# A change to a kernel

A Trainium2 kernel in Tile for eight cores. Each change is traced through the code before it is run; then its result is given, and at the end why.

## The inputs

From the reference program:

~~~python
kernel_name = 'mk_conv_attn_hybrid_d2_conv_nhwc384_r4_f24f1f'
~~~

The reference program's inputs, by name, type and shape, before any split over the cores:

~~~text
x: bfloat16 [32, 16, 16, 96]
L0_conv_w_qkv: bfloat16 [96, 288]
L0_conv_b_qkv: bfloat16 [288]
L0_conv_w_proj: bfloat16 [96, 96]
L0_conv_b_proj: bfloat16 [96]
L1_attn_qkv_w: bfloat16 [96, 288]
L1_attn_qkv_b: bfloat16 [288]
L1_attn_proj_w: bfloat16 [96, 96]
L1_attn_proj_b: bfloat16 [96]
L1_attn_lambda_k1: bfloat16 [12, 8]
L1_attn_lambda_v1: bfloat16 [12, 8]
L1_attn_lambda_k2: bfloat16 [12, 8]
L1_attn_lambda_v2: bfloat16 [12, 8]
L1_ffn_gate_w: bfloat16 [96, 4]
L1_ffn_gate_b: bfloat16 [4]
L1_ffn_w1: bfloat16 [4, 96, 384]
L1_ffn_b1: bfloat16 [4, 384]
L1_ffn_w2: bfloat16 [4, 384, 96]
L1_ffn_b2: bfloat16 [4, 96]
~~~

## The kernel

This version passes the check below.

~~~python
import math
from contextlib import ExitStack
import numpy as np
import ml_dtypes
import concourse.bass as bass
import concourse.tile as tile
from concourse import mybir
from concourse.libnrt import ArmIdentity
from concourse.kernels.custom_comms.operand import get_peer_info
F32 = mybir.dt.float32
BF16 = mybir.dt.bfloat16
I32 = mybir.dt.int32
AF = mybir.ActivationFunctionType
OP = mybir.AluOpType
AX = mybir.AxisListType
PSUM = bass.MemoryType.PSUM
C = 96
NH = 12
HD = 8
NE = 4
HID = 384
SCALE = HD ** -0.5
LAMBDA_INIT = 0.8 - 0.6 * math.exp(-0.3 * (2 - 1))
_PA = {ArmIdentity(k, n=128).logical: ArmIdentity(k, n=128).pa for k in range(128)}
NCH = 2
T = 512
WARM = (0, 0, 0)
LIMIT = 1e30
ONE2 = 1.0019378662109375
def input_shard_spec():
    return {"x": (("core_a", "core_b", "hbm"), None, None, None)}
def _consts():
    f = np.zeros((128, 96 * 3 + 4 + 24), np.float32)
    i = np.arange(96)
    same = (i[:, None] // HD) == (i[None, :] // HD)
    d = (i[:, None] % HD).astype(np.float64) - (i[None, :] % HD)
    f[:96, 0:96] = np.where(same, np.exp(-(d ** 2) / (2 * 0.5 ** 2)), 0.0)
    f[:96, 96:192] = same
    f[:96, 192:288] = np.where((i[:, None] // 3) == (i[None, :] // 3), -1.0 / 768.0, 0.0)
    for hh in range(4):
        f[:96, 288 + hh] = ((i // HD) % 4) == hh
    f[:24, 292:316] = -np.eye(24)
    b = np.zeros((128, 128 * 3 + 2), np.float32)
    b[:, 0:128] = np.eye(128)
    for im in range(2):
        for w in range(2):
            for r in range(8):
                for u in range(2):
                    for hh in range(2):
                        p = ((im * 16 + w * 8 + r) * 2 + u) * 2 + hh
                        q = ((im * 2 + w) * 2 + u) * 16 + r * 2 + hh
                        b[p, 128 + q] = 1.0
    for w in range(2):
        for j in range(4):
            for rh in range(16):
                b[w * 64 + j * 16 + rh, 256 + j * 32 + w * 16 + rh] = 1.0
    b[0:64, 384] = 1.0
    b[64:128, 385] = 1.0
    return f, b.astype(ml_dtypes.bfloat16)
def kernel(tc, ins, outs):
    nc = tc.nc
    out = outs[0]
    fc_np, bc_np = _consts()
    fc_d = nc.inline_tensor(fc_np, name="fconst")
    bc_d = nc.inline_tensor(bc_np, name="bconst")
    with ExitStack() as es:
        cst = es.enter_context(tc.tile_pool(name="cst", bufs=1))
        wk = es.enter_context(tc.tile_pool(name="wk", bufs=1))
        x_tm = [wk.tile([128, 4, C], BF16, name=f"x_tm{c}") for c in range(NCH)]
        xv = ins["x"].rearrange("(c i) h (w j) d -> c (i h w) (j d)", c=NCH, j=4)
        nc.sync.dma_start(out=x_tm[0][:].rearrange("p j c -> p (j c)"), in_=xv[0])
        nc.scalar.dma_start(out=x_tm[1][:].rearrange("p j c -> p (j c)"), in_=xv[1])
        bc = cst.tile([128, 386], BF16, name="bc")
        nc.sync.dma_start(out=bc[:], in_=bc_d[:, :])
        ident, permx, permo, ind = bc[:, 0:128], bc[:, 128:256], bc[:, 256:384], bc[:, 384:386]
        fc = cst.tile([128, 316], F32, name="fc")
        nc.scalar.dma_start(out=fc[:], in_=fc_d[:, :])
        gmask, bones, ggrp = fc[0:96, 0:96], fc[0:96, 96:192], fc[0:96, 192:288]
        hmask, selm = fc[0:96, 288:292], fc[0:24, 292:316]
        nc.scalar.preload_act_table_set("natural_log_exp_and_others")
        wq0 = cst.tile([96, 288], BF16, name="wq0")
        nc.sync.dma_start(out=wq0[:], in_=ins["L0_conv_w_qkv"][:, :])
        ws = [cst.tile([97, 2, 288], BF16, name=f"ws{c}") for c in range(NCH)]
        for c in range(NCH):
            nc.gpsimd.dma_start(out=ws[c][96:97], in_=ins["L0_conv_b_qkv"][None, None, :].broadcast_to([1, 2, 288]))
        wp0 = cst.tile([97, 96], BF16, name="wp0")
        nc.sync.dma_start(out=wp0[0:96, :], in_=ins["L0_conv_w_proj"][:, :])
        nc.sync.dma_start(out=wp0[96:97, :], in_=ins["L0_conv_b_proj"][None, :])
        lqkv = cst.tile([97, 288], BF16, name="lqkv")
        nc.sync.dma_start(out=lqkv[0:96, :], in_=ins["L1_attn_qkv_w"][:, :])
        nc.sync.dma_start(out=lqkv[96:97, :], in_=ins["L1_attn_qkv_b"][None, :])
        lam = cst.tile([96, 4], BF16, name="lam")
        wp1 = cst.tile([96, 96], BF16, name="wp1")
        t1 = [cst.tile([97, 2, 96], BF16, name=f"t1{c}") for c in range(NCH)]
        gw = cst.tile([97, NE], BF16, name="gw")
        w1 = cst.tile([97, NE, HID], BF16, name="w1")
        w2 = cst.tile([128, NE * 3, C], BF16, name="w2")
        b2blk = cst.tile([16, 4, C], BF16, name="b2blk")
        eps = cst.tile([128, 1], F32, name="eps")
        ones = cst.tile([128, 64], BF16, name="ones")
        vflat = [wk.tile([128, 4 * NH * 18], BF16, name=f"vbd{c}") for c in range(NCH)]
        vbd = [t[:].rearrange("p (g h u e) -> p g h u e", g=4, h=NH, u=2) for t in vflat]
        xn = [wk.tile([97, T], BF16, name=f"xn{c}") for c in range(NCH)]
        oT = [wk.tile([97, 4, 128], BF16, name=f"oT{c}") for c in range(NCH)]
        xaT = [wk.tile([97, 4, 128], BF16, name=f"xaT{c}") for c in range(NCH)]
        xfT = [wk.tile([97, 4, 128], BF16, name=f"xfT{c}") for c in range(NCH)]
        qa = [wk.tile([97, 4, 128], BF16, name=f"qa{c}") for c in range(NCH)]
        nc.vector.memset(eps[:], 1e-5)
        ebase = cst.tile([128, 4, NE], F32, name="ebase")
        nc.vector.memset(ebase[:], math.e)
        wtile = cst.tile([128, 256], BF16, name="wtile")
        nc.vector.memset(wtile[:].bitcast(F32), ONE2)
        def one_row(eng, t):
            eng.memset(t.bitcast(F32), ONE2)
        one_row(nc.vector, ones[:])
        for c in range(NCH):
            one_row(nc.vector, xn[c][96:97, :])
        for c in range(NCH):
            nc.vector.memset(vflat[c][:].bitcast(F32), 0.0)
            for u in range(2):
                nc.vector.memset(vbd[c][u * 64:(u + 1) * 64, :, :, u, 8:9], 1.0)
        for t in (oT[0], xaT[0], oT[1], xaT[1], qa[0], qa[1], xfT[0], xfT[1]):
            one_row(nc.gpsimd, t[96:97].rearrange("p j t -> p (j t)"))
        for k, nme in enumerate(("k1", "v1", "k2", "v2")):
            nc.sync.dma_start(out=lam[:, k:k + 1], in_=ins["L1_attn_lambda_" + nme].rearrange("h (d o) -> (h d) o", o=1))
        nc.sync.dma_start(out=wp1[:], in_=ins["L1_attn_proj_w"][:, :])
        for c in range(NCH):
            nc.gpsimd.dma_start(out=t1[c][96:97], in_=ins["L1_attn_proj_b"][None, None, :].broadcast_to([1, 2, 96]))
        nc.sync.dma_start(out=gw[0:96, :], in_=ins["L1_ffn_gate_w"][:, :])
        nc.sync.dma_start(out=gw[96:97, :], in_=ins["L1_ffn_gate_b"][None, :])
        nc.sync.dma_start(out=w1[0:96, :, :], in_=ins["L1_ffn_w1"].rearrange("e d h -> d e h"))
        nc.gpsimd.dma_start(out=w1[96:97, :, :], in_=ins["L1_ffn_b1"][None, :, :])
        nc.gpsimd.dma_start(out=w2[:], in_=ins["L1_ffn_w2"].rearrange("e h d -> (e h) d").rearrange("(n p) d -> p n d", p=128))
        nc.gpsimd.memset(b2blk[:], 0.0)
        for j in range(4):
            nc.gpsimd.dma_start(out=b2blk[j * 4:(j + 1) * 4, j, :], in_=ins["L1_ffn_b2"][:, :])
        gm = cst.tile([96, 96], F32, name="gm")
        rcs = [wk.tile([128, NH, 2], F32, name=f"rcs{k}") for k in range(4)]
        x2s = [wk.tile([128, 4, C], F32, name=f"x2_{c}") for c in range(NCH)]
        qT = [wk.tile([96, T], BF16, name=f"qT{c}") for c in range(NCH)]
        kT = [wk.tile([96, T], BF16, name=f"kT{c}") for c in range(NCH)]
        qx = [wk.tile([96, 4, T], BF16, name=f"qx{c}") for c in range(NCH)]
        sc = [wk.tile([128, 4, NE], F32, name=f"sc{c}") for c in range(NCH)]
        ge = [wk.tile([128, 4, NE], F32, name=f"ge{c}") for c in range(NCH)]
        gates = [wk.tile([128, 4, NE], F32, name=f"gt{c}") for c in range(NCH)]
        def setup(mm):
            lprod = cst.tile([96, 2], F32, name="lprod")
            nc.gpsimd.tensor_tensor(out=lprod[:], in0=lam[:, 0:4:2], in1=lam[:, 1:4:2], op=OP.mult)
            ps = mm()
            nc.tensor.matmul(ps[0:96, 0:2], lhsT=bones, rhs=lprod[:], start=True, stop=True)
            lexp = cst.tile([96, 2], F32, name="lexp")
            nc.scalar.activation(lexp[:], ps[0:96, 0:2], AF.Exp)
            lsc = cst.tile([96, 1], F32, name="lsc")
            nc.gpsimd.tensor_tensor(out=lsc[:], in0=lexp[:, 0:1], in1=lexp[:, 1:2], op=OP.subtract)
            nc.gpsimd.tensor_scalar(out=lsc[:], in0=lsc[:], scalar1=-SCALE, scalar2=SCALE * (1.0 - LAMBDA_INIT), op0=OP.mult, op1=OP.add)
            nc.gpsimd.tensor_scalar(out=gm[:], in0=gmask, scalar1=lsc[:, 0:1], scalar2=None, op0=OP.mult)
        def layernorm(xp, c, nm, xT, mm, sl):
            st = wk.tile([128, 4, 6], F32, name=f"{nm}st{c}{sl}")
            mv = wk.tile([128, 4, 2], F32, name=f"{nm}mv{c}{sl}")
            src = [xp[j // 2][:, (j % 2) * 96:(j % 2 + 1) * 96] for j in range(4)]
            for j in range(4):
                nc.vector.bn_stats(st[:, j, :], src[j])
            for j in range(4):
                nc.vector.bn_aggr(mv[:, j, :], st[:, j, :])
            yield
            rs = wk.tile([128, 4], F32, name=f"{nm}rs{c}{sl}")
            nc.scalar.activation(rs[:], mv[:, :, 1], AF.Ln, bias=eps[:, 0:1])
            nc.scalar.activation(rs[:], rs[:], AF.Exp, scale=-0.5)
            yield
            nb = wk.tile([128, 2], F32, name=f"{nm}nb{c}{sl}")
            nc.vector.scalar_tensor_tensor(out=nb[:], in0=mv[:, 2:4, 0], scalar=-1.0, in1=rs[:, 2:4], op0=OP.mult, op1=OP.mult)
            xh = [wk.tile([128, C], BF16, name=f"{nm}xh{c}{j}{sl}") for j in range(4)]
            pt = [mm(BF16) for _ in range(2)]
            for j in (0, 2, 1, 3):
                if j < 2:
                    nc.vector.tensor_scalar(out=xh[j][:], in0=src[j], scalar1=mv[:, j, 0:1], scalar2=rs[:, j:j + 1],
                                            op0=OP.subtract, op1=OP.mult)
                else:
                    nc.scalar.activation(xh[j][:], src[j], AF.Identity, bias=nb[:, j - 2:j - 1], scale=rs[:, j:j + 1])
            for j in range(4):
                nc.tensor.transpose(pt[j // 2][0:96, (j % 2) * 128:(j % 2 + 1) * 128], xh[j][:], ident)
            yield
            for half in range(2):
                o_ = xT[0:96, half * 2:half * 2 + 2, :].rearrange("p j t -> p (j t)")
                if half == 0:
                    nc.vector.tensor_copy(out=o_, in_=pt[half][0:96, 0:256])
                else:
                    nc.scalar.copy(out=o_, in_=pt[half][0:96, 0:256])
            yield
        def prep(c, mm):
            x = x_tm[c]
            xsq = wk.tile([128, 4, C], BF16, name=f"xsq{c}")
            nc.scalar.activation(xsq[:], x[:], AF.Square)
            pst = mm()
            for j in range(4):
                nc.tensor.matmul(pst[0:96, 0:2], lhsT=x[:, j, :], rhs=ind, start=(j == 0), stop=(j == 3))
            for j in range(4):
                nc.tensor.matmul(pst[0:96, 2:4], lhsT=xsq[:, j, :], rhs=ind, start=(j == 0), stop=(j == 3))
            sst = wk.tile([96, 4], F32, name=f"sst{c}")
            nc.vector.tensor_copy(out=sst[:], in_=pst[0:96, 0:4])
            yield
            pt = mm(BF16)
            for j in range(4):
                nc.tensor.transpose(pt[0:96, j * 128:(j + 1) * 128], x[:, j, :], permx)
            yield
            pg = pst[0:96, 8:12]
            nc.tensor.matmul(pg, lhsT=ggrp, rhs=sst[:], start=True, stop=True)
            gg = wk.tile([96, 4], F32, name=f"gg{c}")
            nc.vector.tensor_copy(out=gg[:], in_=pg)
            msq = wk.tile([96, 2], F32, name=f"msq{c}")
            nc.vector.tensor_tensor(out=msq[:], in0=gg[:, 0:2], in1=gg[:, 0:2], op=OP.mult)
            gv = wk.tile([96, 2], F32, name=f"gv{c}")
            nc.vector.scalar_tensor_tensor(out=gv[:], in0=gg[:, 2:4], scalar=-1.0, in1=msq[:], op0=OP.mult, op1=OP.subtract)
            nc.vector.tensor_scalar(out=gv[:], in0=gv[:], scalar1=0.0, scalar2=1e-5, op0=OP.max, op1=OP.add)
            yield
            grs = wk.tile([96, 2], F32, name=f"grs{c}")
            ptv = pt[0:96, 0:512].rearrange("q (j i v h) -> q i v j h", j=4, i=2, v=4)
            xo = [xn[c][0:96, i * 256:(i + 1) * 256].rearrange("q (v j h) -> q v j h", v=4, j=4) for i in range(2)]
            nc.scalar.activation(xo[0], ptv[:, 0], AF.Identity, bias=gg[:, 0:1])
            nc.scalar.activation(grs[:], gv[:], AF.Ln)
            nc.scalar.activation(grs[:], grs[:], AF.Exp, scale=-0.5)
            nc.scalar.activation(xo[1], ptv[:, 1], AF.Identity, bias=gg[:, 1:2])
            yield
            for i in range(2):
                nc.vector.tensor_scalar(out=ws[c][0:96, i, :], in0=wq0[:], scalar1=grs[:, i:i + 1], scalar2=None, op0=OP.mult)
            yield
            pq, pk, pv = mm(), mm(), mm()
            for i in range(2):
                nc.tensor.matmul(pq[0:96, i * 256:(i + 1) * 256], lhsT=ws[c][:, i, 0:96], rhs=xn[c][:, i * 256:(i + 1) * 256], start=True, stop=True)
            for i in range(2):
                nc.tensor.matmul(pk[0:96, i * 256:(i + 1) * 256], lhsT=ws[c][:, i, 96:192], rhs=xn[c][:, i * 256:(i + 1) * 256], start=True, stop=True)
            for i in range(2):
                for w in range(2):
                    nc.tensor.matmul(pv[:, (i * 2 + w) * 96:(i * 2 + w + 1) * 96], lhsT=xn[c][:, i * 256 + w * 128:i * 256 + (w + 1) * 128],
                                     rhs=ws[c][:, i, 192:288], start=True, stop=True)
            yield
            nc.scalar.activation(qT[c][:], pq[0:96, :], AF.Copy, scale=SCALE)
            nc.scalar.copy(out=kT[c][:], in_=pk[0:96, :])
            yield
            for hh in range(4):
                nc.vector.tensor_scalar(out=qx[c][:, hh, :], in0=qT[c][:], scalar1=hmask[:, hh:hh + 1], scalar2=None, op0=OP.mult)
            yield
            for u in range(2):
                o_ = vbd[c][u * 64:(u + 1) * 64, :, :, u, 0:8]
                i_ = pv[u * 64:(u + 1) * 64, 0:384].rearrange("p (g h d) -> p g h d", g=4, h=NH)
                nc.vector.tensor_copy(out=o_, in_=i_)
            yield
        def win(i, fn):
            for w in range(2):
                for u in range(2):
                    fn(u, w, i * 256 + (w * 2 + u) * 64)
        def rowmax(c, i, mm):
            kx = wk.tile([96, 4, 256], BF16, name=f"kx{c}{i}")
            for hh in range(4):
                nc.vector.tensor_scalar(out=kx[:, hh, :], in0=kT[c][:, i * 256:(i + 1) * 256], scalar1=hmask[:, hh:hh + 1], scalar2=None, op0=OP.mult)
            mrow = wk.tile([24, 24, 128], BF16, name=f"mrow{c}{i}")
            mx = wk.tile([128, 3, 8], BF16, name=f"mx{c}{i}")
            for g in range(3):
                s = mm()
                win(i, lambda u, w, t0: nc.tensor.matmul(
                    s[u * 64:(u + 1) * 64, w * 256:(w + 1) * 256], lhsT=qT[c][g * 32:(g + 1) * 32, t0:t0 + 64],
                    rhs=kx[g * 32:(g + 1) * 32, :, t0 - i * 256:t0 - i * 256 + 64], start=True, stop=True))
                nc.vector.tensor_reduce(mx[:, g, :], s[:].rearrange("p (h s) -> p h s", s=64), axis=AX.X, op=OP.max)
            pm = mm(BF16)
            nc.tensor.transpose(pm[0:24, 0:128], mx[:].rearrange("p g h -> p (g h)"), ident)
            mT = wk.tile([24, 128], BF16, name=f"mT{c}{i}")
            nc.vector.tensor_copy(out=mT[:], in_=pm[0:24, 0:128])
            for k in range(24):
                nc.vector.tensor_scalar(out=mrow[:, k, :], in0=mT[:], scalar1=selm[:, k:k + 1], scalar2=None, op0=OP.mult)
            return mrow
        def scores(c, i, mm, sl=""):
            mrow = rowmax(c, i, mm) if sl else None
            p = wk.tile([128, 3, 2, 4, 64], BF16, name=f"p{c}{i}{sl}")
            for g in range(3):
                s = mm()
                win(i, lambda u, w, t0: nc.tensor.matmul(
                    s[u * 64:(u + 1) * 64, w * 256:(w + 1) * 256], lhsT=kT[c][g * 32:(g + 1) * 32, t0:t0 + 64],
                    rhs=qx[c][g * 32:(g + 1) * 32, :, t0:t0 + 64], start=True, stop=not sl))
                if sl:
                    for u in range(2):
                        nc.tensor.matmul(s[u * 64:(u + 1) * 64, :], lhsT=ones[0:24, 0:64],
                                         rhs=mrow[:, g * 8:(g + 1) * 8, u * 64:(u + 1) * 64], start=False, stop=True)
                nc.scalar.activation(p[:, g].rearrange("p w h t -> p (w h t)"), s[:], AF.Exp)
            return p
        def values(c, i, p, mm, sl=""):
            po = mm()
            for h in range(NH):
                for w in range(2):
                    nc.tensor.matmul(po[w * 64:(w + 1) * 64, h * 18:h * 18 + 18], lhsT=p[:, h // 4, w, h % 4, :],
                                     rhs=vbd[c][:, i * 2 + w, h, :, :], start=True, stop=True)
            pov = po[:, 0:216].rearrange("p (h u e) -> p h u e", u=2, e=9)
            rc = rcs[c * 2 + i]
            nc.vector.reciprocal(rc[:], pov[:, :, :, 8])
            o = [wk.tile([128, C], BF16, name=f"o{c}{i}{u}{sl}") for u in range(2)]
            for u in range(2):
                nc.vector.tensor_tensor(out=o[u][:].rearrange("p (h d) -> p h d", d=8), in0=pov[:, :, u, 0:8],
                                        in1=rc[:, :, u:u + 1].broadcast_to([128, NH, 8]), op=OP.mult)
            yield
            pt = mm(BF16)
            for u in range(2):
                nc.tensor.transpose(pt[0:96, u * 128:(u + 1) * 128], o[u][:], permo)
            o_ = oT[c][0:96, :, i * 64:(i + 1) * 64].rearrange("q j (r u h) -> q j r u h", u=2, h=2)
            i_ = pt[0:96, 0:256].rearrange("q (u j r h) -> q j r u h", u=2, j=4, h=2)
            nc.vector.tensor_copy(out=o_, in_=i_)
            yield
        def tail(c, mm, sl=""):
            x = x_tm[c]
            def proj(ps, stop):
                for half in range(2):
                    nc.tensor.matmul(ps[half][:, 0:192], lhsT=ident, rhs=x[:, half * 2:half * 2 + 2, :].rearrange("p j c -> p (j c)"), start=True, stop=False)
                    for jj in range(2):
                        nc.tensor.matmul(ps[half][:, jj * 96:(jj + 1) * 96], lhsT=oT[c][:, half * 2 + jj, :], rhs=wp0[:], start=False, stop=stop and jj == 1)
            px1 = [mm(), mm()]
            proj(px1, True)
            xT = xaT[c]
            yield from layernorm(px1, c, "a", xT, mm, sl)
            fk = wk.tile([128, 4, 192], BF16, name=f"fk{c}{sl}")
            pkv = [mm() for _ in range(2)]
            ex = [wk.tile([128, 384], BF16, name=f"ex{c}{half}{sl}") for half in range(2)]
            for half in range(2):
                for jj in range(2):
                    nc.tensor.matmul(pkv[half][:, jj * 192:(jj + 1) * 192], lhsT=xT[:, half * 2 + jj, :], rhs=lqkv[:, 96:288], start=True, stop=True)
                nc.scalar.activation(ex[half][:], pkv[half][:, 0:384], AF.Exp)
            pq = mm()
            nc.tensor.matmul(pq[0:96, :], lhsT=lqkv[:, 0:96], rhs=xT[:].rearrange("p j t -> p (j t)"), start=True, stop=True)
            yield
            for half in range(2):
                nc.vector.tensor_scalar(out=ex[half][:], in0=ex[half][:], scalar1=1.0, scalar2=None, op0=OP.min)
                nc.vector.scalar_tensor_tensor(out=fk[:, half * 2:half * 2 + 2, :].rearrange("p j n -> p (j n)"), in0=pkv[half][:, 0:384],
                                               scalar=0.0, in1=ex[half][:], op0=OP.max, op1=OP.add)
            nc.scalar.copy(out=qa[c][0:96].rearrange("p j t -> p (j t)"), in_=pq[0:96, :])
            px2 = [mm(), mm()]
            proj(px2, False)
            yield
            ag = wk.tile([96, 2, 96], BF16, name=f"ag{c}{sl}")
            pa = [mm() for _ in range(2)]
            for i in range(2):
                for j in range(4):
                    nc.tensor.matmul(pa[i][0:96, 0:96], lhsT=fk[i * 64:(i + 1) * 64, j, 96:192], rhs=fk[i * 64:(i + 1) * 64, j, 0:96],
                                     start=(j == 0), stop=(j == 3))
                nc.vector.tensor_tensor(out=ag[:, i, :], in0=pa[i][0:96, 0:96], in1=gm[:], op=OP.mult)
            yield
            pt1 = mm()
            for i in range(2):
                nc.tensor.matmul(pt1[0:96, i * 96:(i + 1) * 96], lhsT=ag[:, i, :], rhs=wp1[:], start=True, stop=True)
            nc.scalar.copy(out=t1[c][0:96].rearrange("p i n -> p (i n)"), in_=pt1[0:96, 0:192])
            yield
            for j in range(4):
                for i in range(2):
                    nc.tensor.matmul(px2[j // 2][i * 64:(i + 1) * 64, (j % 2) * 96:(j % 2 + 1) * 96], lhsT=qa[c][:, j, i * 64:(i + 1) * 64],
                                     rhs=t1[c][:, i, :], start=False, stop=(j % 2 == 1))
            yield from layernorm(px2, c, "f", xfT[c], mm, sl)
            for half in range(2):
                x2h = x2s[c][:, half * 2:half * 2 + 2, :].rearrange("p j c -> p (j c)")
                if c == 0:
                    nc.scalar.copy(out=x2h, in_=px2[half][:, 0:192])
                else:
                    nc.vector.tensor_copy(out=x2h, in_=px2[half][:, 0:192])
            if c == NCH - 1:
                nc.scalar.preload_act_table_set("gelu_and_others")
            pgt = mm()
            for j in range(4):
                nc.tensor.matmul(pgt[:, j * 4:(j + 1) * 4], lhsT=xfT[c][:, j, :], rhs=gw[:], start=True, stop=True)
            s_, g_ = sc[c], ge[c]
            pg_ = pgt[:, 0:16].rearrange("p (j e) -> p j e", e=NE)
            mx = wk.tile([128, 4, 1], F32, name=f"mxg{c}{sl}")
            nc.vector.tensor_reduce(mx[:], pg_, axis=AX.X, op=OP.max)
            nc.vector.tensor_tensor(out=s_[:], in0=pg_, in1=mx[:].broadcast_to([128, 4, NE]), op=OP.subtract)
            if c == 0:
                nc.scalar.activation(g_[:], s_[:], AF.Exp)
            else:
                nc.gpsimd.tensor_tensor(out=g_[:], in0=ebase[:], in1=s_[:], op=OP.pow)
            yield
        def gate(c, ytile):
            s_, g_ = sc[c], ge[c]
            rank = wk.tile([128, 4, 4], F32, name=f"rank{c}")
            cmp = wk.tile([128, 4, 4, 4], F32, name=f"cmp{c}")
            nc.gpsimd.memset(cmp[:], 0.0)
            for e in range(NE):
                if e > 0:
                    nc.vector.tensor_tensor(out=cmp[:, :, e, 0:e], in0=s_[:, :, 0:e], in1=s_[:, :, e:e + 1].broadcast_to([128, 4, e]), op=OP.is_ge)
                if e < NE - 1:
                    nc.vector.tensor_tensor(out=cmp[:, :, e, e + 1:4], in0=s_[:, :, e + 1:4], in1=s_[:, :, e:e + 1].broadcast_to([128, 4, 3 - e]), op=OP.is_gt)
            nc.vector.tensor_reduce(rank[:], cmp[:], axis=AX.X, op=OP.add)
            gk = wk.tile([128, 4, 4], F32, name=f"gk{c}")
            nc.vector.scalar_tensor_tensor(out=gk[:], in0=rank[:], scalar=2.0, in1=g_[:], op0=OP.is_lt, op1=OP.mult)
            zs = wk.tile([128, 4, 2], F32, name=f"zs{c}")
            nc.vector.tensor_reduce(zs[:, :, 0:1], g_[:], axis=AX.X, op=OP.add)
            nc.vector.tensor_reduce(zs[:, :, 1:2], gk[:], axis=AX.X, op=OP.add)
            den = wk.tile([128, 4, 1], F32, name=f"den{c}")
            nc.vector.scalar_tensor_tensor(out=den[:, :, 0], in0=zs[:, :, 0], scalar=1e-9, in1=zs[:, :, 1], op0=OP.mult, op1=OP.add)
            nc.vector.reciprocal(den[:], den[:])
            nc.vector.tensor_tensor(out=gates[c][:], in0=gk[:], in1=den[:].broadcast_to([128, 4, 4]), op=OP.mult)
            gb = wk.tile([128, 16], BF16, name=f"gb{c}")
            nc.gpsimd.tensor_copy(out=gb[:], in_=gates[c][:].rearrange("p j e -> p (j e)"))
            pgT = ytile(BF16)
            nc.tensor.transpose(pgT[0:16, 0:128], gb[:], ident)
            gT = wk.tile([16, 128], BF16, name=f"gT{c}")
            nc.vector.tensor_copy(out=gT[:], in_=pgT[0:16, 0:128])
            pgb = ytile(F32)
            nc.tensor.matmul(pgb[:, 0:384], lhsT=gT[:], rhs=b2blk[:].rearrange("p j c -> p (j c)"), start=True, stop=True)
            x2 = x2s[c][:].rearrange("p j c -> p (j c)")
            nc.vector.tensor_tensor(out=x2, in0=pgb[:, 0:384], in1=x2, op=OP.add)
        def pools(st, sl=""):
            sm = st.enter_context(tc.tile_pool(name=f"m{sl}", bufs=7, space=PSUM, reuse_waits="tile"))
            def mm(dt=F32):
                return sm.tile([128, 512 if dt == F32 else 1024], dt, name=f"mm{sl}")
            return mm
        ORDERED = {mybir.EngineType.PE, mybir.EngineType.Activation, mybir.EngineType.DVE}
        def step(*gens):
            for g in gens:
                next(g, None)
        def drain(g):
            for _ in g:
                pass
        with ExitStack() as st:
            mm = pools(st)
            wp = st.enter_context(tc.tile_pool(name="wp", bufs=1, space=PSUM))
            wps = wp.tile([128, 256], F32, name="wps")
            st.enter_context(tc.manual_schedule(engines=ORDERED))
            def warm(n):
                for _ in range(n):
                    nc.tensor.matmul(wps[:], lhsT=wtile[:, 0:128], rhs=wtile[:], start=True, stop=True)
            warm(WARM[0])
            A, B = prep(0, mm), prep(1, mm)
            step(A, A, A)
            warm(WARM[1])
            step(B, B)
            step(A)
            step(B)
            step(A, A, B)
            warm(WARM[1])
            step(A, A)
            P, V = {}, {}
            P[0] = scores(0, 0, mm)
            step(B, B)
            step(A)
            step(B)
            P[1] = scores(0, 1, mm)
            step(B)
            V[0] = values(0, 0, P[0], mm)
            step(V[0])
            P[2] = scores(1, 0, mm)
            step(B)
            step(V[0])
            V[1] = values(0, 1, P[1], mm)
            step(V[1])
            P[3] = scores(1, 1, mm)
            step(V[1])
            TA, TB = tail(0, mm), tail(1, mm)
            step(TA)
            setup(mm)
            V[2] = values(1, 0, P[2], mm)
            step(V[2], TA, V[2], TA)
            V[3] = values(1, 1, P[3], mm)
            step(V[3], TA, V[3])
            step(TB)
            good = wk.tile([128, 2, 96], BF16, name="good")
            for k in range(4):
                rf = rcs[k][:].rearrange("p h u -> p (h u)")
                nc.gpsimd.tensor_scalar(out=good[:, 0, k * 24:(k + 1) * 24], in0=rf, scalar1=LIMIT, scalar2=None, op0=OP.is_le)
                nc.gpsimd.tensor_scalar(out=good[:, 1, k * 24:(k + 1) * 24], in0=rf, scalar1=1.0 / LIMIT, scalar2=None, op0=OP.is_ge)
            for k in range(20):
                step(TA)
                warm(WARM[2] if k < 12 else 0)
                step(TB)
                warm(WARM[2] if k < 12 else 0)
                if k == 5:
                    pb = mm()
                    nc.tensor.matmul(pb[0:1, 0:192], lhsT=ones[:, 0:1], rhs=good[:].rearrange("p n k -> p (n k)"), start=True, stop=True)
                    flag = wk.tile([1, 1], I32, name="flag")
                    with nc.allow_low_precision("a flag"):
                        nc.vector.tensor_reduce(flag[:], pb[0:1, 0:192], axis=AX.X, op=OP.min)
        rv = nc.values_load(flag[0:1, 0:1], min_val=0, max_val=128, skip_runtime_bounds_check_because="a count of partitions")
        for c in range(NCH):
            with tc.If(rv < 128), ExitStack() as st:
                mm = pools(st, f"s{c}")
                for i in range(2):
                    drain(values(c, i, scores(c, i, mm, "s"), mm, "s"))
        with tc.If(rv < 128), ExitStack() as st:
            mm = pools(st, "st")
            for c in range(NCH):
                drain(tail(c, mm, "s"))
        recv = wk.tile([128, NCH, 8, 384], BF16, name="recv")
        mine = [wk.tile([128, 4, C], BF16, name=f"mine{c}") for c in range(NCH)]
        with ExitStack() as st:
            big = st.enter_context(tc.tile_pool(name="big", bufs=2, space=PSUM, reuse_waits="tile"))
            yp = st.enter_context(tc.tile_pool(name="yp", bufs=2, space=PSUM, reuse_waits="tile"))
            def ytile(dt):
                return yp.tile([128, 512 if dt == F32 else 1024], dt, name="py")
            st.enter_context(tc.manual_schedule(engines=ORDERED))
            hs, acc = {}, list(x2s)
            def hidden(c, e):
                hp = big.tile([128, 3, 512], F32, name="big")
                for k in range(3):
                    nc.tensor.matmul(hp[:, k, :], lhsT=w1[:, e, k * 128:(k + 1) * 128], rhs=xfT[c][:].rearrange("p j t -> p (j t)"),
                                     start=True, stop=True)
                h = hs[c, e] = wk.tile([128, 3, 512], BF16, tag="h", bufs=3, name="h")
                nc.scalar.activation(h[:], hp[:], AF.Gelu)
            def combine(c, e):
                h, py = hs[c, e], ytile(F32)
                dst = mine[c] if e == NE - 1 else wk.tile([128, 4, C], F32, tag="acc", bufs=2, name="acc")
                for j in range(4):
                    for k in range(3):
                        nc.tensor.matmul(py[:, j * 96:(j + 1) * 96], lhsT=h[:, k, j * 128:(j + 1) * 128], rhs=w2[:, e * 3 + k, :],
                                         start=(k == 0), stop=(k == 2))
                for j in range(4):
                    nc.vector.scalar_tensor_tensor(out=dst[:, j, :], in0=py[:, j * 96:(j + 1) * 96], scalar=gates[c][:, j, e:e + 1],
                                                   in1=acc[c][:, j, :], op0=OP.mult, op1=OP.add)
                acc[c] = dst
            order = [(c, e) for c in range(NCH) for e in range(NE)]
            hidden(*order[0])
            hidden(*order[1])
            gate(0, ytile)
            for k, ce in enumerate(order):
                combine(*ce)
                if k + 2 < len(order):
                    hidden(*order[k + 2])
                if k == 0:
                    gate(1, ytile)
        ov = out.rearrange("(r c i) h (w j) d -> c (i h w) r (j d)", r=8, c=NCH, j=4)
        with tc.collective(replica_groups=[list(range(8))], shared_outs=[recv[:]], sems=NCH) as cc:
            for arm in tc.SwitchCoreId([mybir.EngineType.Pool, mybir.EngineType.SP], n=128):
                rank = arm.logical % 8
                root = arm.logical - rank
                if rank == 0:
                    cc.wait_entry_barrier(synchronizes=[recv[:]])
                    for c in range(NCH):
                        cc.wait_inc(cc.sems[c], sum(_inc(root + r, root) for r in range(1, 8)), acquire=[recv[:, c]])
                        nc.sync.dma_start(out=ov[c, :, 0, :], in_=mine[c][:].rearrange("p j c -> p (j c)"))
                        nc.sync.dma_start(out=ov[c, :, 1:8, :], in_=recv[:, c, 1:8, :])
                else:
                    peer = get_peer_info(_PA[arm.logical], _PA[root])
                    for c in range(NCH):
                        cc.remote_dma(recv[:, c, rank, :], mine[c][:].rearrange("p j c -> p (j c)"), remote_sem=cc.sems[c],
                                      pid=peer.peer_pid, routing_id=peer.peer_routing_id, dma_engine_mask=peer.peer_dma_mask)
def _inc(src, dst):
    return bin(get_peer_info(_PA[src], _PA[dst]).peer_dma_mask).count("1")
~~~

## The check

Each version is built for the chip and then run in the instruction-level simulator with its race detector on. The run must end, and the outputs must be finite and agree with the reference within bounds. A version can fail by a data race, a semaphore race, a deadlock, NaN or inf, wrong values, a read of memory that it has not written, or a refusal by the build. The simulator fills memory that was never written with NaN and refuses most reads of bytes that still belong to an earlier tile. Tile gives a tile its slot at its first write; tiles of one tag take their slots in the order in which the code first writes them, while other ready work may be reordered; a deadlock over slots is found when the kernel is built. The race detector takes semaphore waits and drains, with what follows from them, as order. Queue order serves between TensorE's matmuls and transposes, except in the row-tile case below; on another engine it does not order a compute instruction's write after an earlier compute instruction's read, whatever the distance. It also counts as data races, when nothing orders them, two engines on one PSUM bank and 32-partition quadrant, reads included; two matmuls from different row tiles of one tiling mode into one bank and quadrant; and two Pool instructions in which different Q7 cores both read or both write the same 16 partitions, the cores being counted from each operand's start partition. A wait on an engine's compute instruction covers its earlier compute instructions. Most reads of SBUF or PSUM bytes last written under another tensor's name are refused, padding included.

## Change 1, to the kernel above

~~~diff
--- before.py
+++ after.py
@@ -416,11 +416,13 @@
         with ExitStack() as st:
             mm = pools(st)
             wp = st.enter_context(tc.tile_pool(name="wp", bufs=1, space=PSUM))
-            wps = wp.tile([128, 256], F32, name="wps")
+            def mm1(dt=F32):
+                return wp.tile([128, 512 if dt == F32 else 1024], dt, name="mm1")
             st.enter_context(tc.manual_schedule(engines=ORDERED))
             def warm(n):
+                wps = mm1() if n else None
                 for _ in range(n):
-                    nc.tensor.matmul(wps[:], lhsT=wtile[:, 0:128], rhs=wtile[:], start=True, stop=True)
+                    nc.tensor.matmul(wps[:, 0:256], lhsT=wtile[:, 0:128], rhs=wtile[:], start=True, stop=True)
             warm(WARM[0])
             A, B = prep(0, mm), prep(1, mm)
             step(A, A, A)
@@ -460,23 +462,27 @@
                 rf = rcs[k][:].rearrange("p h u -> p (h u)")
                 nc.gpsimd.tensor_scalar(out=good[:, 0, k * 24:(k + 1) * 24], in0=rf, scalar1=LIMIT, scalar2=None, op0=OP.is_le)
                 nc.gpsimd.tensor_scalar(out=good[:, 1, k * 24:(k + 1) * 24], in0=rf, scalar1=1.0 / LIMIT, scalar2=None, op0=OP.is_ge)
-            for k in range(20):
+            def attn_again(c):
+                with tc.If(rv < 128):
+                    for i in range(2):
+                        drain(values(c, i, scores(c, i, mm1, "s"), mm1, "s"))
+                    nc.scalar.preload_act_table_set("natural_log_exp_and_others")
+            rv = None
+            for k in range(14):
                 step(TA)
-                warm(WARM[2] if k < 12 else 0)
                 step(TB)
-                warm(WARM[2] if k < 12 else 0)
-                if k == 5:
+                if k == 2:
                     pb = mm()
                     nc.tensor.matmul(pb[0:1, 0:192], lhsT=ones[:, 0:1], rhs=good[:].rearrange("p n k -> p (n k)"), start=True, stop=True)
                     flag = wk.tile([1, 1], I32, name="flag")
                     with nc.allow_low_precision("a flag"):
                         nc.vector.tensor_reduce(flag[:], pb[0:1, 0:192], axis=AX.X, op=OP.min)
-        rv = nc.values_load(flag[0:1, 0:1], min_val=0, max_val=128, skip_runtime_bounds_check_because="a count of partitions")
-        for c in range(NCH):
-            with tc.If(rv < 128), ExitStack() as st:
-                mm = pools(st, f"s{c}")
-                for i in range(2):
-                    drain(values(c, i, scores(c, i, mm, "s"), mm, "s"))
+                if k == 4:
+                    rv = nc.values_load(flag[0:1, 0:1], min_val=0, max_val=128, skip_runtime_bounds_check_because="a count of partitions")
+                if k in (6, 8):
+                    attn_again((k - 6) // 2)
+            drain(TA)
+            drain(TB)
         with tc.If(rv < 128), ExitStack() as st:
             mm = pools(st, "st")
             for c in range(NCH):
~~~

### Trace

1. Hunks, in the diff's order.
- Pool `wp` (bufs=1, PSUM): the fixed tile `wps` goes. `mm1(dt)` makes a one-bank tile of tag `mm1`, F32 [128,512] or BF16 [128,1024]. `warm` takes an `mm1` tile only when n > 0.
- The loop shrinks from 20 trips to 14, without warms. The flag (`pb`, `flag`) moves from k=5 to k=2, and `values_load` goes inside the scope at k=4.
- `attn_again(c)` runs under `tc.If(rv < 128)` at k=6 (c=0) and k=8 (c=1), on `mm1` instead of a fresh seven-slot pool, and ends with an activation-table preload.
- `drain(TA)` and `drain(TB)` are added. The two later attention Ifs go; the `"st"` tail If stays.

2. Warm calls. `WARM = (0, 0, 0)`, so `wps = mm1() if n else None` gives None and the loop body never runs. No `None[:, 0:256]` is evaluated. This closes at `for _ in range(n)`.

3. PSUM space. An `mm1` tile is 512·4 = 2048 bytes in F32 or 1024·2 = 2048 in BF16, one bank. `pools` has bufs=7, so 7 + 1 = 8 banks, the number that the Trainium skill's PSUM page gives per partition. It fits.

4. Are 14 trips enough? `tail` yields four times in layernorm "a", then after `pq`, `px2`, `ag` and `t1` (8), four in layernorm "f" (12), and once at the end (13). Before the loop TA has taken 1 + 2 + 1 = 4 steps and TB 1. At trip k TA takes step 5+k and TB step 2+k. TA step 13 falls at k=8, TB step 13 at k=11. At k=13 both are exhausted, so the two drains add nothing.

5. Does moving `pb` overfill the seven `mm` slots? Live tiles by trip:
- k=0: TA5 holds pkv×2 and pq, TB holds px1×2: 5.
- k=1: TA6 adds px2×2 (7 at most) and its evacuations free three. TB3 adds pt×2 (6), and px1 is then read out: 4.
- k=2: TA7 adds pa×2 (6), then frees them. TB4 frees pt. Only TA's px2×2 remain, so `pb` makes 3.
- k=3: TA8 takes pt1 and TB5 takes three. `pb` is freed by the `flag` reduction, which stands earlier in DVE order.
- k=6: TA px2×2 and pt×2, TB px2×2, and pt1: exactly 7.
- k=8: TA13 frees px2 after its copies and uses pgt, while TB holds px2×2: no more than 5.

The pairing TA(5+k), TB(2+k) is the old one, and no trip needs eight.

6. Can the early flag form a cycle? The `pb` matmul waits for `good` on Pool. `good` waits for the four `rcs`, whose reciprocals in `values` stand before the loop. Pool's `setup` chain waits for `lexp` on ACT, also earlier. Nothing there waits for k=2 or later, and `flag` is written at k=2 before `values_load` reads it at k=4. This closes.

7. Can one `mm1` slot serve the retry? For i=0, `rowmax` writes `s` and `tensor_reduce` reads it, three times. `pm` is transposed into and copied to `mT`. `scores` writes `s`, then Exp reads it, three times. `po` is read by the reciprocal and both multiplies before the next `mm1` call makes `pt`. `pt` is copied into `oT`. No code keeps two `mm1` tiles live: each last read precedes the next first write in program order. Keeping PE, ACT and DVE in written order therefore makes no cycle. The first `s` of i=1, and of c=1, waits only for that copy.

8. Does the retry disturb the tails in flight? Its shared writes are `oT[c]` and `rcs`. TA reads `oT[0]` in steps 1 and 6, that is k=1 at the latest, and the If for c=0 stands at k=6. TB reads `oT[1]` at step 6, k=4, and its If stands at k=8. `rcs` is read by `good` earlier. These write-after-read pairs go through tracked tiles. TB's px2 groups are open over the first If, from TB6 to TB9, but `mm1` occupies another bank, so a start flag there clears none of their bits.

9. If the branch is taken, are the results still repaired? TA and TB may have used the bad `oT`, but the `"st"` block reruns `tail` for both c after both retries and rewrites `xfT`, `x2s`, `sc` and `ge`. The retry's own arithmetic deserves a look. In `scores` with `sl`, the w=1 matmul with `start=True` clears the bank's bits on the same quadrants as the w=0 columns, so the later `start=False` matmul overwrites those columns. These lines are unchanged, so with the passing version's inputs the branch is probably not entered: ordinary scores keep the softmax sums between 1/`LIMIT` and `LIMIT`, and the count is 128.

10. Activation tables. The gelu preload sits in TB13, k=11, after both Ifs. The retry uses Exp and ends with `preload_act_table_set("natural_log_exp_and_others")`, the set already active when the branch is skipped. Both paths meet with the same set, and TA13's Exp and TB's Ln and Exp keep it.

11. Names. `rv = None` is rebound at k=4 in the same function, and `attn_again` reads it when called at k=6, so it sees the register value. The `"st"` If uses the same `rv`. The wk names with suffix "s" occur once per (c, i), since the old attention Ifs are gone.

12. Ifs inside `manual_schedule`, with `mm` tiles live across them: do the waits survive a skipped branch? Tile makes the If a discrete unit and generates the semaphores around it. Nothing after the first If reads an `mm1` tile made inside it except through reuse in the second. Whether the builder accepts an If in this scope is not settled by a printed line; no printed line refuses it.

13. Weighing. No slot cycle, missing writer or illegal operand was found. The riskiest new access is the reuse of the single `mm1` slot within and across the Ifs, closed by `nc.vector.tensor_copy(out=o_, in_=i_)` at the end of `values`. The other exposure is the rewrite of `oT[c]`, closed by the step count. The forecast is a pass, with remaining doubt about control flow inside the ordered scope.

Verdict before the run: it passes the check (chance of passing: 70 in 100).

### Result

The version passed the check.

## Why change 1 passed

A near version deadlocked:

~~~text
concourse.bass_interp.DeadlockException: Deadlock detected!
Tile mm_765 (needed by I-757, BassTileConditionalBlock from kernel.py::464) is waiting for a slot of tag 'mm' (without tag= or offset=, a tile's tag is its name) of pool 'm' (bufs=7); only 6 of that tag's slots are held (by mm_623, mm_624, mm_706, mm_707, mm_743, mm_744), but this control-flow block can't start until as many are free as its body uses.
If the tiles on a line above must be live at the same time, raise bufs= for their tag or give some of them another tag.
[cut]
~~~

From that version to this one:

~~~diff
--- before.py
+++ after.py
@@ -417,9 +417,11 @@
             mm = pools(st)
             wp = st.enter_context(tc.tile_pool(name="wp", bufs=1, space=PSUM))
-            wps = wp.tile([128, 256], F32, name="wps")
+            def mm1(dt=F32):
+                return wp.tile([128, 512 if dt == F32 else 1024], dt, name="mm1")
             st.enter_context(tc.manual_schedule(engines=ORDERED))
             def warm(n):
+                wps = mm1() if n else None
                 for _ in range(n):
-                    nc.tensor.matmul(wps[:], lhsT=wtile[:, 0:128], rhs=wtile[:], start=True, stop=True)
+                    nc.tensor.matmul(wps[:, 0:256], lhsT=wtile[:, 0:128], rhs=wtile[:], start=True, stop=True)
             warm(WARM[0])
             A, B = prep(0, mm), prep(1, mm)
@@ -464,5 +466,5 @@
                 with tc.If(rv < 128):
                     for i in range(2):
-                        drain(values(c, i, scores(c, i, mm, "s"), mm, "s"))
+                        drain(values(c, i, scores(c, i, mm1, "s"), mm1, "s"))
                     nc.scalar.preload_act_table_set("natural_log_exp_and_others")
             rv = None
@@ -482,7 +484,8 @@
             drain(TA)
             drain(TB)
-            with tc.If(rv < 128):
-                for c in range(NCH):
-                    drain(tail(c, mm, "s"))
+        with tc.If(rv < 128), ExitStack() as st:
+            mm = pools(st, "st")
+            for c in range(NCH):
+                drain(tail(c, mm, "s"))
         recv = wk.tile([128, NCH, 8, 384], BF16, name="recv")
         mine = [wk.tile([128, 4, C], BF16, name=f"mine{c}") for c in range(NCH)]
~~~

The change puts `attn_again` between steps of `TA` and `TB`, while their PSUM tiles are live. After `step(TB)` at k=6, six `mm` slots are held: `TA` keeps px2×2 and pt×2, `TB` keeps px2×2. Their last readers (`TA`'s copies out of pt in step 12 and out of px2 in step 13, `TB`'s steps 9 to 13) come after the If in the written order.

The deciding rule comes from the message: a control-flow block "can't start until as many are free as its body uses". In the near version the body called `scores(c, i, mm, "s")` and `values(..., mm, "s")`. One of seven slots was free, the block waited for more, and the six held slots could be released only after it. The message's block is at line 464, which the second hunk's header makes `with tc.If(rv < 128):` in `attn_again`. The build found the cycle, so nothing reached a chip.

Here the body draws on `mm1`, from `wp` with `bufs=1`, through `drain(values(c, i, scores(c, i, mm1, "s"), mm1, "s"))`. As `WARM = (0, 0, 0)`, no `mm1` tile is live outside the Ifs, so its single slot is free when each block starts. The 7 + 1 slots fill the eight banks.

The original kept its Ifs after the loop, with pools of their own.

The trace in hindsight. The trace reached the pass without the deciding rule. Step 5 recounts correctly: k=6 peaks at seven, and six stay held after pt1 is read. Step 7 showed that the body's tiles are never needed two at a time in one slot, but neither step asked what slots the If needs before it can start. Step 13 accordingly credits the last `tensor_copy`, where the separate `mm1` tag is what keeps the block startable.

Step 12 rested on unseen builder behaviour; the result settles that an If is accepted inside the ordered scope. Step 9's doubt about the `start=True` on w=1 stays open if the branch was not entered; those lines stand unchanged in the first kernel, so it is no fault of the change (not run).

To carry over. When a conditional block is moved between interleaved steps under a fixed engine order, count the slots held at that point for every tag of which its body first writes a tile: the block can't start until as many are free as its body uses, and tiles whose last readers come after it cannot give theirs up. A tag of its own for the body avoids the cycle.
